# A change to a kernel

A Trainium2 kernel in raw Bass. Each change is traced through the code before it is run; then its result is given, and at the end why.

## The inputs

The reference program's inputs, by name, type and shape:

~~~text
x: float32 [4, 512, 512]
ctx_1024: float32 [4, 512, 256]
L0_attn_wq: float32 [512, 512]
L0_attn_wk: float32 [512, 512]
L0_attn_wv: float32 [512, 512]
L0_attn_wo: float32 [512, 512]
L0_attn_fq1_w: float32 [32, 32]
L0_attn_fq1_b: float32 [32]
L0_attn_fq2_w: float32 [32, 32]
L0_attn_fq2_b: float32 [32]
L0_attn_fk1_w: float32 [32, 32]
L0_attn_fk1_b: float32 [32]
L0_attn_fk2_w: float32 [32, 32]
L0_attn_fk2_b: float32 [32]
L0_attn_norm_w: float32 [32]
L0_xattn_in_proj_w: float32 [512, 256]
L0_xattn_conv_w: float32 [512, 1, 4]
L0_xattn_conv_b: float32 [512]
L0_xattn_x_proj_w: float32 [48, 512]
L0_xattn_dt_proj_w: float32 [512, 16]
L0_xattn_dt_proj_b: float32 [512]
L0_xattn_A_log: float32 [512, 16]
L0_xattn_D: float32 [512]
L0_ffn_gate_w: float32 [2048, 512]
L0_ffn_gate_b: float32 [2048]
L0_ffn_val_w: float32 [2048, 512]
L0_ffn_val_b: float32 [2048]
L0_ffn_out_w: float32 [512, 2048]
L0_ffn_out_b: float32 [512]
~~~

## The kernel

This version passes the check below. Parts that the changes do not touch are left out, as marked.

~~~python
from contextlib import ExitStack
import concourse.bass as bass
from concourse import mybir
fp32 = mybir.dt.float32
bf16 = mybir.dt.bfloat16
fp8 = mybir.dt.float8e4
ALU = mybir.AluOpType
ACT = mybir.ActivationFunctionType
AX = mybir.AxisListType
P = 128
BATCH, L, D = 4, 512, 512
CTX = 256
HEADS, DK = 16, 32
GROUPS = HEADS * DK // P
HPG = P // DK
TT = L // P
KT = D // P
N = 16
RANK = 16
TAPS = 4
# ... lines 21 to 24 left out
WPC = WCH // 3
SCALE = DK ** -0.5
# ... lines 27 to 30 left out
UNITS = 2 * N
TOTAL = BATCH * UNITS
W_IN, W_MISC, W_ATTN = 16 * 9, 16 * 9, 16 * 4
SETUP_V = 15
class Signal:
    def __init__(self, ctx, nc, name, per_row):
        self.sem = ctx.enter_context(nc.semaphore(name))
        self.per_row = per_row
    def at(self, b, n=None):
        return self.sem, b * self.per_row + (self.per_row if n is None else n)
class Banks:
    def __init__(self, ctx, nc, name, count, products):
        self.banks = [ctx.enter_context(nc.psum_tensor(f"{name}{k}", [P, 512], fp32)) for k in range(count)]
        self.full_sem = [ctx.enter_context(nc.semaphore(f"{name}{k}_full")) for k in range(count)]
        self.drained_sem = [ctx.enter_context(nc.semaphore(f"{name}{k}_drained")) for k in range(count)]
        self.place, self.order = {}, [key for key, _ in products]
        used, last = [0] * count, [-1] * count
        for i, (key, allowed) in enumerate(products):
            k = min(allowed, key=lambda k: last[k])
            assert key not in self.place
            self.place[key] = (k, used[k])
            used[k] += 1
            last[k] = i
        self.emitted = 0
    def begin(self, *key):
        assert self.order[self.emitted] == key, (self.order[self.emitted], key)
        self.emitted += 1
    def bank(self, *key):
        return self.banks[self.place[key][0]]
    def full(self, *key):
        return self.full_sem[self.place[key][0]]
    def drained(self, *key):
        return self.drained_sem[self.place[key][0]]
    def free_at(self, *key):
        k, r = self.place[key]
        return self.drained_sem[k], r
    def full_at(self, *key):
        k, r = self.place[key]
        return self.full_sem[k], r + 1
    def drained_at(self, *key):
        k, r = self.place[key]
        return self.drained_sem[k], r + 1
    def all_full_at(self, *keys):
        last = {}
        for key in keys:
            k, r = self.place[key]
            last[k] = max(last.get(k, -1), r)
        return [(self.full_sem[k], r + 1) for k, r in last.items()]
    def all_drained_at(self, *keys):
        last = {}
        for key in keys:
            k, r = self.place[key]
            last[k] = max(last.get(k, -1), r)
        return [(self.drained_sem[k], r + 1) for k, r in last.items()]
def quarters(half):
    return (2 * half, 2 * half + 1)
def front_products(b):
    return [(b, "xin", e) for e in range(KT)] + [(b, "xdbl")]
def attention_products(b):
    out = []
    for g in range(GROUPS):
        out += [(b, m, g) for m in ("q1", "q2", "k1", "k2")]
        if g + 1 < GROUPS:
            out += [(b, "q", g + 1)]
        if g:
            out += [(b, "ms", g - 1)]
        if b + 1 < BATCH and g == 2:
            out += [(b + 1, "dt", 0), (b + 1, "dt", 1)]
        out += [(b, "kfT", g), (b, "S", g, 0), (b, "S", g, 1), (b, "kv", g)]
        if g + 1 < GROUPS:
            out += [(b, "k", g + 1)]
        out += [(b, "o", g), (b, "S", g, 2), (b, "S", g, 3)]
        if g + 1 < GROUPS:
            out += [(b, "v", g + 1)]
        if b == 0 and g == 1:
            out += [(0, "gsum")]
    return out
def ffn_products(f, b):
    out = [(f, "rT")] + [(f, "xqT", k) for k in range(KT)]
    for t in range(TT):
        for c in range(HC):
            out += [(f, "G", t, c), (f, "V", t, c)]
            if t == TT - 1 and b is not None and b + 1 < BATCH:
                out += [(b + 1, "xin", c)]
            if t and c in (1, 2):
                out += [(f, "hT", t - 1, j) for j in quarters(c - 1)]
        if t:
# ... lines 118 to 136 stand in the diff
        out += on(every, [(f, "yT", t) for t in range(TT)])
        out += on(every, ffn_products(f, b if b < BATCH else None))
        if b < BATCH:
            out += on(every, [(b, "q", 0), (b, "k", 0)])
        out += on(every, [(f, "hT", TT - 1, j) for j in quarters(0)])
        if b + 1 < BATCH:
# ... lines 143 to 149 stand in the diff
    return out
FIRST_POINTS = [("r", i) for i in range(4)] + [("a", g, i) for g in range(GROUPS) for i in range(7)]
LATER_POINTS = ([("r", i) for i in range(8)]
                + [("f", t, i) for t in range(TT) for i in range(2 if t else 3)]
                + [("a", g, i) for g in range(GROUPS) for i in (0, 2, 4, 6)][:-1])
assert len(FIRST_POINTS) == len(LATER_POINTS) == UNITS
# ... lines 156 to 161 stand in the diff
def decoder_layer(nc, x, ctxT, wqT, wkT, wvT, woT, fmaps, fbias, normw, inT, convw, convb, xpT, dtpT, dtb, alog,
                  dskip, wffn, ffbias, outb, ident, ident16, id96, causal, headones, out, parts):
    ctx = ExitStack()
    with ctx:
        def sb(name, shape, dt=fp32):
            return ctx.enter_context(nc.sbuf_tensor(name, shape, dt))
        def signal(name, per_row):
            return Signal(ctx, nc, name, per_row)
        def once(name):
            return ctx.enter_context(nc.semaphore(name))
        WQ, WK, WV, WO = (sb(n, [P, KT, D]) for n in ("WQ", "WK", "WV", "WO"))
        FM = sb("FM", [P, 4, P])
        FB = sb("FB", [P, 4])
# ... lines 175 to 177 left out
        CW = sb("CW", [P, KT, TAPS])
        CB = sb("CB", [P, KT])
        WXP = sb("WXP", [P, KT, 2 * N + RANK])
        WDT = sb("WDT", [2 * N + RANK, D])
        DTB = sb("DTB", [P, KT])
        ACOL = sb("ACOL", [P, KT, N])
        DSK = sb("DSK", [P, KT])
        W8 = sb("W8", [P, WCH, 1024], fp8)
        BROW = sb("BROW", [P, HID], bf16)
        RP = sb("RP", [P, TT, 2, 64], bf16)
# ... lines 188 to 191 left out
        IDF = sb("IDF", [P, P])
        IDB = sb("IDB", [P, P], bf16)
        ID96 = sb("ID96", [96, 32], bf16)
        CAUSAL = sb("CAUSAL", [P, P])
        HONES = sb("HONES", [P, P])
        BIAS = sb("BIAS", [P, HID // 64])
        BREST = sb("BREST", [P, HID // 64])
        BPART = sb("BPART", [P, 3, HID // 64], bf16)
        EPSC = sb("EPSC", [P, 1])
        MAGICC = sb("MAGICC", [P, 1])
        MAGICN = sb("MAGICN", [P, 1])
        SHIFTC = sb("SHIFTC", [P, 1])
        ONEC = sb("ONEC", [P, 1])
        XBC = sb("XBC", [2 * N + RANK, L])
# ... lines 206 to 215 stand in the diff
        XNT = sb("XNT", [P, KT, L])
        OT = sb("OT", [P, KT, L])
        ARENA = sb("ARENA", [P, 6144])
        CT = X1[:, 0:CTX // P, :]
        DECAY, decay_before, turn = [], [], 0
        for u in range(TOTAL):
            point = (LATER_POINTS if u >= UNITS else FIRST_POINTS)[u % UNITS]
            if point in (("f", 1, 0), ("f", 1, 1)):
                DECAY.append(("OT", point[2]))
            else:
                DECAY.append(("DEC", turn % 4))
                turn += 1
            decay_before.append(max((m for m in range(u) if DECAY[m] == DECAY[u]), default=None))
# ... lines 229 to 237 left out
        KFN = part(3072, 512).rearrange("p (c d) -> p c d", c=TT)
        V = [part(3584 + 512 * i, 512).rearrange("p (c d) -> p c d", c=TT) for i in range(2)]
        ST = [part(4608 + 512 * i, 512) for i in range(2)]
        BCR = X1[0:32, 2, :]
        BC2 = X1[0:32, 3, 0:L // 2].bitcast(bf16)
# ... lines 243 to 245 left out
        Z = part(0, 2048).rearrange("p (t d) -> p t d", t=TT)
        KVB = part(5632, 384).rearrange("p (c d) -> p c d", c=3)
        XQT = part(1024, 1024, bf16).rearrange("p (k t) -> p k t", k=KT)
        G = [part(2048 + 512 * i, 512) for i in range(2)]
        HT = part(3072, 1024, bf16).rearrange("p (k t) -> p k t", k=HK)
# ... lines 251 to 265 left out
        RSTD = sb("RSTD", [P, TT])
        NMR = sb("NMR", [P, TT])
        AMX = sb("AMX", [P, TT])
        AMC = sb("AMC", [P, TT])
        RIN = sb("RIN", [P, TT])
        SXQ = sb("SXQ", [P, TT])
        SDQ = sb("SDQ", [P, 2, TT])
        RSC = sb("RSC", [P, TT, 2])
        RS2 = sb("RS2", [P, TT, 2])
        RS3 = sb("RS3", [P, TT, 2])
        HAM = sb("HAM", [P, 5, TT])
        SHO = sb("SHO", [P, TT])
        ABS = sb("ABS", [P, WCH])
        ASUM = sb("ASUM", [P, 3])
# ... lines 280 to 287 stand in the diff
        w_attn = once("w_attn")
        bias_parts = once("bias_parts")
        parts_stored = once("parts_stored")
        brow_loaded = once("brow_loaded")
        w_misc = once("w_misc")
        x_loaded = signal("x_loaded", 16)
        xb_loaded = signal("xb_loaded", 16)
        ctx_loaded = signal("ctx_loaded", 16)
        out_stored = signal("out_stored", 16 * TT)
        setup_v = once("setup_v")
        setup_a = once("setup_a")
        w_abs = [once(f"w_abs{i}") for i in range(len(ABS_STAGE))]
# ... lines 300 to 302 left out
        tern_done = once("tern_done")
        gam_step = once("gam_step")
        tap_done = signal("tap_done", KT)
        conv_step = signal("conv_step", KT * (TAPS - 2))
        u_ready = signal("u_ready", KT)
        split_step = signal("split_step", 5)
        bc_parts = signal("bc_parts", 1)
        dt_raw = signal("dt_raw", KT)
        ex_ready = signal("ex_ready", KT)
        series_ready = signal("series_ready", KT)
        ln_ready = signal("ln_ready", KT)
        sp_step = signal("sp_step", 3 * KT)
# ... lines 315 to 321 stand in the diff
        da_ready = signal("da_ready", UNITS)
        b_bcast = signal("b_bcast", UNITS)
        dbu_done = signal("dbu_done", UNITS)
        scan_done = signal("scan_done", UNITS)
        hc_done = signal("hc_done", UNITS)
        y_summed = signal("y_summed", UNITS)
        ln_stats = [signal(f"ln{i}_stats", 2 * TT) for i in range(3)]
        ln_log = [signal(f"ln{i}_log", 1) for i in range(3)]
        ln_rstd = [signal(f"ln{i}_rstd", 1) for i in range(3)]
        nmr_step = signal("nmr_step", 1)
        xn_ready = signal("xn_ready", TT)
        kv_step = signal("kv_step", GROUPS)
        kv_ready = signal("kv_ready", GROUPS)
# ... lines 335 to 341 stand in the diff
        rp_step = signal("rp_step", 5)
        h_step = signal("h_step", 6 * TT)
        hr_ready = signal("hr_ready", 2 * TT)
        bias_added = signal("bias_added", 1)
        block = ctx.enter_context(nc.Block())
        @block.sync
        def _(sp):
            def context(b):
                sp.dma_start(CT, ctxT[b].rearrange("(k p) t -> p k t", p=P)).then_inc(ctx_loaded.sem, 16)
            def c_row(u):
                b, _, n = unit(u)
                if u % UNITS == 0:
                    sp.wait_ge(*c_stored.at(b))
                if u >= 3:
                    sp.wait_ge(*hc_done.at(0, u - 2))
                sp.dma_start(CROW[u % 3][:, :], c_rows[b, n].partition_broadcast(P)).then_inc(c_loaded[u % 3].sem, 16)
            def store_c(b):
                sp.wait_ge(*R.drained_at(b, "xdbl"))
                sp.dma_start(c_rows[b], XBC[N:2 * N, :]).then_inc(c_stored.sem, 16)
# ... lines 361 to 381 left out
            for dst, src in ((WIN[:, :, :], inT.rearrange("(k p) n -> p k n", p=P)),
                             (CW[:, :, :], convw), (CB[:, :], convb),
                             (WXP[:, :, :], xpT.rearrange("(k p) n -> p k n", p=P)),
                             (WDT[2 * N:, :], dtpT), (DTB[:, :], dtb), (ACOL[:, :, :], alog), (DSK[:, :], dskip),
# ... lines 386 to 388 left out
            for dst, src in ((IDF[:, :], ident), (IDB[:, :], ident16), (CAUSAL[:, :], causal),
# ... lines 390 to 425 left out
            for b in range(1, BATCH):
                f = b - 1
                sp.wait_ge(*R.full_at(f, "o", GROUPS - 1))
                sp.dma_start(XB, x[b].rearrange("(t p) d -> p t d", p=P)).then_inc(xb_loaded.sem, 16)
                for j in range(UNITS):
# ... lines 431 to 440 left out
                    if b * UNITS + j + 3 < TOTAL:
# ... lines 442 to 448 left out
        def _(pe):
            def product(key, terms, ready=()):
# ... lines 451 to 453 left out
                for n, (o, lhs, rhs, start) in enumerate(terms):
                    last = pe.matmul(o, lhs, rhs, start=start, stop=n == len(terms) - 1)
                last.then_inc(R.full(*key), 1)
# ... lines 457 to 463 left out
            def xdbl(b):
                key = (b, "xdbl")
                product(key, over_k(R.bank(*key)[0:2 * N + RANK, :], [(WXP[:, k, :], U[:, k, :]) for k in range(KT)]),
                        [u_ready.at(b)])
            def step_size(b, e):
                key = (b, "dt", e)
                product(key, over_k(R.bank(*key)[:, :], [(WDT[2 * N:, e * P:(e + 1) * P], XBC[2 * N:, :])]),
                        [R.drained_at(b, "xdbl")])
            def transposes(key, source, ready):
# ... lines 473 to 476 left out
                for i in range(KT):
                    last = pe.transpose(o[:, i * P:(i + 1) * P], source(i), IDF[:, :])
                last.then_inc(R.full(*key), 1)
# ... lines 480 to 486 left out
            def v(b, g):
# ... lines 488 to 491 left out
                for t in range(TT):
                    for k in range(KT):
                        last = pe.matmul(o[:, t * P:(t + 1) * P], XNT[:, k, t * P:(t + 1) * P],
                                         WV[:, k, g * P:(g + 1) * P], start=k == 0, stop=k == KT - 1)
                last.then_inc(R.full(*key), 1)
# ... lines 497 to 502 left out
            def kv(b, g):
# ... lines 504 to 508 left out
                for c in range(TT - 1):
                    last = pe.matmul(o[:, c * P:(c + 1) * P], KFN[:, c, :], V[(g + 1) % 2][:, c, :], start=True, stop=True)
                last.then_inc(R.full(*key), 1)
            def scores(b, g, h):
# ... lines 513 to 518 left out
                for c in range(TT):
                    last = pe.matmul(o[:, c * P:(c + 1) * P], KF[rows, c * P:(c + 1) * P],
                                     QF[rows, c * P:(c + 1) * P], start=True, stop=True)
                last.then_inc(R.full(*key), 1)
            def attend(b, g, pair):
                key = (b, "o", g)
                o = R.bank(*key)
                if pair == 0:
# ... lines 527 to 529 left out
                    for c in range(1, TT):
                        pe.matmul(o[:, c * P:(c + 1) * P], KVB[:, c - 1, :], QF[:, c * P:(c + 1) * P],
                                  start=c == 1, stop=False, skip_group_check=True)
# ... lines 533 to 535 left out
                for c in range(TT):
                    for h in heads:
                        rows = slice(DK * h, DK * (h + 1))
                        last = pe.matmul(o[rows, c * P:(c + 1) * P], V[(g + 1) % 2][:, c, rows],
                                         ST[h % 2][:, c * P:(c + 1) * P], start=False, stop=True,
                                         skip_group_check=True)
                if pair:
                    last.then_inc(R.full(*key), 1)
            def mean_square(b, g):
                key = (b, "ms", g)
                product(key, over_k(R.bank(*key)[:, :], [(HONES[:, :], OT[:, g, :])]), [sq_ready.at(b, g + 1)])
            def project(b, t):
                key = (b, "wo", t)
                product(key, over_k(R.bank(*key)[:, :],
                                    [(OT[:, k, t * P:(t + 1) * P], WO[:, k, :]) for k in range(KT)]),
                        [R.drained_at(b, "o", GROUPS - 1)])
            def mixer_T(b, t):
                transposes((b, "yT", t), lambda e: Z[:, e, t * P:(t + 1) * P], [yg_ready.at(b)])
            def spread_b(u):
                b, _, n = unit(u)
                if u >= 2:
                    pe.wait_ge(*dbu_done.at(0, u - 1))
                if u % UNITS == 0:
# ... lines 559 to 586 stand in the diff
                R.begin(*key)
                pe.wait_ge(*R.free_at(*key))
                pe.wait_ge(*rp_step.at(f))
                for t in range(TT):
                    last = pe.transpose(o[:, t * P:(t + 1) * P], RP[:, t, :, :].rearrange("p g r -> p (g r)"),
                                        IDB[:, :])
                last.then_inc(R.full(*key), 1)
            def rows_T(f, k):
                transposes((f, "xqT", k), lambda t: OT[:, t, k * P:(k + 1) * P], [xr_ready.at(f)])
            def up(f, t, c):
                if t == 0 and c == 0:
                    pe.wait_ge(brow_loaded, 16 * 6)
                    for r in R.all_drained_at((f, "rT"), *((f, "xqT", k) for k in range(KT))):
                        pe.wait_ge(*r)
                for i, m in enumerate(("G", "V")):
# ... lines 602 to 607 left out
                    for k in range(KT):
                        w = W8[:, WPC * i + 2 * k + c // 2, (c % 2) * 512:(c % 2) * 512 + 512]
                        last = pe.matmul(o, XQT[:, k, t * P:(t + 1) * P], w, start=False, stop=k == KT - 1)
                    last.then_inc(R.full(*key), 1)
# ... lines 612 to 614 left out
            def down(f, t):
# ... lines 616 to 620 left out
                pe.matmul(o[:, 0:2], ZROW[:, :], ZROW[:, 0:2], start=True, stop=False,
                          skip_group_check=True)
                for k in range(HK):
                    last = pe.matmul(o, HT[:, k, :], W8[:, 2 * WPC + k // 2, (k % 2) * 512:(k % 2) * 512 + 512],
                                     start=False, stop=k == HK - 1, skip_group_check=True)
                last.then_inc(R.full(*key), 1)
            def attention(b):
                for g in range(GROUPS):
                    more = g + 1 < GROUPS
# ... lines 630 to 677 left out
                v(0, 0)
                units(0, "r", 2)
                for e in range(KT):
                    xin(1, e)
                units(0, "r", 3)
                xdbl(1)
                pe.wait_ge(setup_v, SETUP_V)
                attention(0)
            def step(b, f):
                new = b is not None
                front = new and b + 1 < BATCH
                mean_square(f, GROUPS - 1)
                if new:
# ... lines 691 to 698 stand in the diff
                    units(b, "r", 1)
                    units(b, "r", 2)
                    for k in range(KT):
# ... lines 702 to 709 stand in the diff
                units(b, "r", 6)
                scales_T(f)
                for k in range(KT):
                    rows_T(f, k)
                units(b, "r", 7)
                for t in range(TT):
                    for c in range(HC):
                        up(f, t, c)
                        if t == TT - 1 and front:
                            xin(b + 1, c)
                        if t and c in (1, 2):
                            for j in quarters(c - 1):
                                hidden_T(f, t - 1, j)
# ... lines 723 to 746 left out
        def _(act):
            def drain(key, dst, src):
                act.wait_ge(*R.full_at(*key))
                act.activation(dst, src, ACT.Copy).then_inc(R.drained(*key), 1)
            def tap(b, e):
# ... lines 752 to 754 left out
                act.activation(U[:, e, :], R.bank(b, "xin", e)[:, :], ACT.Identity, bias=CB[:, e:e + 1],
                               scale=CW[:, e, TAPS - 1:TAPS]).then_inc(tap_done.sem, 1)
            def silu_u(b, e):
                act.wait_ge(*R.drained_at(b, "xin", e))
                act.activation(U[:, e, :], U[:, e, :], ACT.Silu).then_inc(u_ready.sem, 1)
            def rstd(b, i):
# ... lines 761 to 763 left out
                act.activation(RSTD[:, :], LNV[:, :], ACT.Exp, scale=-0.5).then_inc(ln_rstd[i].sem, 1)
            def step_size(b, e):
# ... lines 766 to 773 left out
                act.activation(ex, ex, ACT.Exp, scale=-1.0).then_inc(ex_ready.sem, 1)
            def logs(b, e):
                if b:
                    act.wait_ge(*dbu_done.at(b - 1, N * (e // 2 + 1)))
                act.wait_ge(*ex_ready.at(b, e + 1))
                act.activation(DU[:, e, :], EXS[e], ACT.Square, bias=SHIFTC[:, :], scale=THIRD_ROOT)\
                   .then_inc(series_ready.sem, 1)
                act.activation(LOGS[e], EXS[e], ACT.Ln, bias=ONEC[:, :]).then_inc(ln_ready.sem, 1)
            def decay(u):
                b, h, n = unit(u)
                act.wait_ge(*dt_ready.at(b, 2 * h + 2))
                if DECAY[u][0] == "OT":
                    act.wait_ge(*ot_zeroed.at(b - 1))
                elif decay_before[u] is not None:
                    act.wait_ge(*scan_done.at(0, decay_before[u] + 1))
                to = decay_of(u)
                for i in range(2):
# ... lines 791 to 806 stand in the diff
                    return
# ... lines 808 to 817 stand in the diff
                    for m in tern_at(j - 1):
                        ternary(m)
            def values(b, g):
                drain((b, "v", g), V[(g + 1) % 2].rearrange("p c d -> p (c d)"), R.bank(b, "v", g)[:, :])
            def first_factor(b, g, i):
                name, dst = (("q1", T1), ("k1", T2))[i]
                act.wait_ge(*R.full_at(b, name, g))
                act.activation(dst, R.bank(b, name, g)[:, :], ACT.Identity, bias=FB[:, 2:3] if i else FBS[:, :],
                               scale=1.0 if i else SCALE).then_inc(R.drained(b, name, g), 1)
            def square(b, g):
                act.wait_ge(*R.full_at(b, "o", g))
                act.activation(OT[:, g, :], R.bank(b, "o", g)[:, :], ACT.Square).then_inc(sq_ready.sem, 1)
            def rms(b, g):
                key = (b, "ms", g)
                act.wait_ge(*R.full_at(*key))
                act.activation(OT[:, g, :], R.bank(*key)[:, :], ACT.Ln, bias=EPSC[:, :], scale=1.0 / DK)\
                   .then_inc(R.drained(*key), 1)
                act.wait_ge(*R.drained_at(*key))
                act.activation(OT[:, g, :], OT[:, g, :], ACT.Exp, scale=-0.5).then_inc(rms_ready.sem, 1)
            def gate_z(b, t):
                act.wait_ge(*nmr_step.at(b, 1))
                act.activation(Z[:, t, :], X1[:, t, :], ACT.Silu, bias=NMR[:, t:t + 1],
                               scale=RSTD[:, t:t + 1]).then_inc(sz_ready.sem, 1)
# ... lines 841 to 845 left out
            def integers(key, dst):
                act.wait_ge(*R.full_at(*key))
                act.activation(dst, R.bank(*key)[:, :], ACT.Identity, bias=MAGICN[:, :])\
# ... lines 849 to 852 left out
            def gate(f, t, c):
# ... lines 854 to 857 left out
                act.activation(G[n % 2], R.bank(f, "G", t, c)[:, :], ACT.Silu, scale=SDQ[:, 0, t:t + 1])\
                   .then_inc(R.drained(f, "G", t, c), 1)
            def round_rows(f):
                act.wait_ge(*q_step.at(f, 4))
                for t in range(TT):
                    act.activation(OT[:, t, :], OT[:, t, :], ACT.Identity, bias=MAGICC[:, :], scale=SXQ[:, t:t + 1])\
                       .then_inc(xr_ready.sem, 1)
            def round_hidden(f, t):
                act.wait_ge(*h_step.at(f, 6 * (t + 1)))
                for half in range(2):
                    h = hidden_half(t, half)
                    act.activation(h, h, ACT.Identity, bias=MAGICC[:, :], scale=HAM[:, 3, t:t + 1])\
                       .then_inc(hr_ready.sem, 1)
            def ternary(j):
# ... lines 872 to 874 left out
                act.activation(W8[:, j, :], TERN_STAGE[tern_buffer(j)], ACT.Identity, bias=MAGICN[:, :],
# ... lines 876 to 890 left out
            def x_proj(b):
                drain((b, "xdbl"), XBC[:, :], R.bank(b, "xdbl")[0:2 * N + RANK, :])
            def attention(b, f):
                for g in range(GROUPS):
                    more = g + 1 < GROUPS
# ... lines 896 to 923 left out
                square(b, GROUPS - 1)
            def first_row():
                tap(0, 0)
                tap(0, 1)
                tap(0, 2)
                silu_u(0, 0)
                tap(0, 3)
                for e in range(1, KT):
                    silu_u(0, e)
                x_proj(0)
                exp_and_log()
                rstd(0, 0)
                step_size(0, 0)
                for e in range(1, KT):
                    step_size(0, e)
                    logs(0, e - 1)
# ... lines 940 to 947 stand in the diff
                units(0, "r", 1)
                values(0, 0)
                units(0, "r", 2)
                for e in range(KT):
                    tap(1, e)
                units(0, "r", 3)
# ... lines 954 to 959 stand in the diff
                new = b is not None
                front = new and b + 1 < BATCH
                rms(f, GROUPS - 1)
                if new:
                    units(b, "r", 0)
                    for e in (2, 3):
                        step_size(b, e)
                    units(b, "r", 1)
                    rstd(b, 0)
# ... lines 969 to 976 stand in the diff
                exp_and_log()
                if new:
                    normed_columns(b)
                units(b, "r", 3)
                units(b, "r", 4)
                units(b, "r", 5)
# ... lines 983 to 989 stand in the diff
                units(b, "r", 7)
                rows_T(f)
                if new:
                    for i in (10, 11, 12):
                        decay(b * UNITS + i)
                    act.preload_act_table_set("silu_and_others")
                for t in range(TT):
                    for c in range(HC):
                        gate(f, t, c)
                        if t == TT - 1 and front:
                            tap(b + 1, c)
                        if t and c in (1, 2):
                            for j in quarters(c - 1):
                                hidden_T(f, t - 1, j)
                        if t == TT - 1 and front and c:
                            silu_u(b + 1, c - 1)
                    if new:
                        round_hidden(f, t)
                        if t == 1:
                            exp_and_log()
                            for i in (13, 14, 15, 16):
                                decay(b * UNITS + i)
# ... lines 1012 to 1017 stand in the diff
                    decay(b * UNITS + 17)
                    decay(b * UNITS + 18)
                for j in quarters(0):
                    hidden_T(f, TT - 1, j)
                if front:
                    x_proj(b + 1)
                for j in quarters(1):
                    hidden_T(f, TT - 1, j)
                if new:
                    values(b, 0)
                    attention(b, f)
            act.wait_ge(w_in, W_IN)
            exp_and_log()
            act.activation(ACOL[:, :, :], ACOL[:, :, :], ACT.Exp).then_inc(setup_a, 1)
            act.wait_ge(setup_v, 5)
            first_row()
            for b in range(1, BATCH):
                step(b, b - 1)
            step(None, BATCH - 1)
        @block.gpsimd
        def _(pool):
            def bias(f):
                pool.wait_ge(*xn2_ready.at(f))
                pool.tensor_tensor(X2[:, :, :], X2[:, :, :], OUTB[:, :].unsqueeze(1).broadcast_to([P, TT, D]),
                                   ALU.add).then_inc(bias_added.sem, 1)
# ... lines 1043 to 1051 stand in the diff
                    bias(u // UNITS - 1)
            bias(BATCH - 1)
        @block.vector
        def _(dve):
            def setup():
                done = 0
                def step(ins, hold=True):
                    nonlocal done
                    done += 1
                    ins.then_inc(setup_v, 1)
                    if hold:
                        dve.wait_ge(setup_v, done)
                step(dve.memset(EPSC[:, :], EPS), False)
# ... lines 1065 to 1073 left out
                step(dve.tensor_scalar(ACOL[:, :, :], ACOL[:, :, :], -1.0, None, ALU.mult), False)
# ... lines 1075 to 1089 left out
            def more_setup(step):
                dve.wait_ge(w_misc, W_MISC)
                step(dve.tensor_scalar(FBS[:, :], FB[:, 0:1], SCALE, None, ALU.mult), False)
                dve.wait_ge(w_attn, W_ATTN)
                step(dve.tensor_scalar(WO[:, :, :], WO[:, :, :], NW[:, 0:1], None, ALU.mult), False)
                step(dve.memset(ZROW[:, :], 0.0), False)
            def flat(a):
                return a[:, :, :].rearrange("p a b -> p (a b)")
# ... lines 1098 to 1104 left out
            def normed(b, i, src, ready):
                dve.wait_ge(*ln_rstd[i].at(b))
                dst = src if i == 0 else OT
                for t in range(TT):
                    dve.tensor_scalar(dst[:, t, :], src[:, t, :], MV[:, t, 0:1], RSTD[:, t:t + 1],
                                      ALU.subtract, ALU.mult).then_inc(ready.sem, 1)
            def conv(b, e):
                dve.wait_ge(*tap_done.at(b, e + 1))
                x_in = R.bank(b, "xin", e)
                for s in range(1, TAPS):
                    if s > 1:
                        dve.wait_ge(*conv_step.at(b, e * (TAPS - 2) + s - 1))
                    ins = dve.scalar_tensor_tensor(U[:, e, s:], x_in[:, 0:L - s], CW[:, e, TAPS - 1 - s:TAPS - s],
                                                   U[:, e, s:], ALU.mult, ALU.add)
# ... lines 1119 to 1132 left out
            def softplus(b, e):
                ex, s, lg = EXS[e], DU[:, e, :], LOGS[e]
                dve.wait_ge(*series_ready.at(b, e + 1))
                dve.scalar_tensor_tensor(s, s, 1.0 - 0.75 ** 2 / 3, ex, ALU.add, ALU.mult).then_inc(sp_step.sem, 1)
                dve.wait_ge(*ln_ready.at(b, e + 1))
                dve.scalar_tensor_tensor(lg, ex, SMALL, lg, ALU.is_lt, ALU.add).then_inc(sp_step.sem, 1)
                dve.wait_ge(*sp_step.at(b, 3 * e + 2))
                dve.tensor_tensor(s, s, lg, ALU.min).then_inc(sp_step.sem, 1)
                dve.wait_ge(*sp_step.at(b, 3 * e + 3))
                dve.wait_ge(*R.drained_at(b, "dt", e))
                dve.tensor_tensor(DT[:, e, :], DT[:, e, :], s, ALU.add).then_inc(dt_ready.sem, 1)
                dve.wait_ge(*dt_ready.at(b, e + 1))
                dve.tensor_tensor(s, DT[:, e, :], U[:, e, :], ALU.mult).then_inc(du_ready.sem, 1)
            def inputs_b(u):
# ... lines 1147 to 1161 stand in the diff
                if u is None:
                    return
                scan(u)
                if u + 1 < TOTAL:
                    inputs_b(u + 1)
                if b == 0:
                    if u == 14:
                        absolute_sums()
                    if u == 17:
                        ternary_scales()
                    for m in tern_at(u):
                        ternary(m)
            def feature(b, g, i):
# ... lines 1175 to 1177 left out
                dve.scalar_tensor_tensor(dst, R.bank(b, two, g)[:, :], FB[:, bias:bias + 1], t, ALU.add, ALU.mult)\
                   .then_inc(R.drained(b, two, g), 1)
            def states(b, g):
                dve.wait_ge(*R.full_at(b, "kv", g))
                kv = R.bank(b, "kv", g)[:, 0:3 * P].rearrange("p (c d) -> p c d", c=TT - 1)
                dve.tensor_tensor(KVB, kv, HONES[:, :].unsqueeze(1).broadcast_to([P, TT - 1, P]), ALU.mult)\
                   .then_inc(R.drained(b, "kv", g), 1)
                dve.wait_ge(*R.drained_at(b, "kv", g))
                dve.tensor_tensor(KVB[:, 1, :], KVB[:, 1, :], KVB[:, 0, :], ALU.add).then_inc(kv_step.sem, 1)
                dve.wait_ge(*kv_step.at(b, g + 1))
                dve.tensor_tensor(KVB[:, 2, :], KVB[:, 2, :], KVB[:, 1, :], ALU.add).then_inc(kv_ready.sem, 1)
            def masked(b, g, c):
                dve.wait_ge(*R.full_at(b, "S", g, c))
                dve.tensor_tensor(ST[c % 2].rearrange("p (h q) -> p h q", h=HPG),
                                  R.bank(b, "S", g, c)[:, :].rearrange("p (h q) -> p h q", h=HPG),
                                  CAUSAL[:, :].unsqueeze(1).broadcast_to([P, HPG, P]), ALU.mult)\
                   .then_inc(R.drained(b, "S", g, c), 1)
            def head_norm(b, g):
                dve.wait_ge(*rms_ready.at(b, g + 1))
                dve.tensor_tensor(OT[:, g, :], R.bank(b, "o", g)[:, :], OT[:, g, :], ALU.mult)\
                   .then_inc(R.drained(b, "o", g), 1)
            def row_scales(f):
# ... lines 1200 to 1207 left out
                dve.tensor_scalar(SXQ[:, :], RIN[:, :], 127.0, None, ALU.mult).then_inc(q_step.sem, 1)
                dve.wait_ge(*q_step.at(f, 4))
                for i in range(2):
                    dve.tensor_scalar(SDQ[:, i, :], AMC[:, :], GA127[:, i:i + 1], None, ALU.mult)\
                       .then_inc(q_step.sem, 1)
                    dve.tensor_scalar(RSC[:, :, i], SXQ[:, :], GAI[:, i:i + 1], None, ALU.mult)\
# ... lines 1214 to 1227 left out
            def gated(f, t, c):
# ... lines 1229 to 1234 left out
                dve.scalar_tensor_tensor(h, R.bank(f, "V", t, c)[:, :],
                                         SDQ[:, 1, t:t + 1], G[(t * HC + c) % 2], ALU.mult, ALU.mult)\
# ... lines 1237 to 1242 left out
            def hidden_scales(f, t):
# ... lines 1244 to 1250 left out
                dve.tensor_scalar(SHO[:, t:t + 1], HAM[:, 1, t:t + 1], GA127[:, 2:3], None, ALU.mult)\
                   .then_inc(h_step.sem, 1)
                dve.wait_ge(*h_step.at(f, s + 5))
                dve.tensor_scalar(HAM[:, 3, t:t + 1], HAM[:, 2, t:t + 1], 127.0, None, ALU.mult)\
                   .then_inc(h_step.sem, 1)
            def round_hidden(f, t):
                dve.wait_ge(*h_step.at(f, 6 * (t + 1)))
                for half in range(2):
                    h = hidden_half(t, half)
                    dve.tensor_scalar(h, h, HAM[:, 3, t:t + 1], MAGIC, ALU.mult, ALU.add).then_inc(hr_ready.sem, 1)
            def result(f, t):
# ... lines 1262 to 1264 left out
                dve.scalar_tensor_tensor(X2[:, t, :], R.bank(f, "O", t)[:, :], SHO[:, t:t + 1], X2[:, t, :],
                                         ALU.mult, ALU.add).then_inc(R.drained(f, "O", t), 1)
            def absolute_sums():
                dve.wait_ge(abs_done, WCH)
                dve.tensor_reduce(ASUM[:, :], ABS[:, :].rearrange("p (w c) -> p w c", w=3), AX.X, ALU.add)\
                   .then_inc(gam_step, 1)
            def ternary_scales():
                dve.wait_ge(*R.full_at(0, "gsum"))
                dve.tensor_scalar(GAM[:, :], R.bank(0, "gsum")[:, 0:3], 1.0 / (HID * D), 1e-5, ALU.mult, ALU.max)\
# ... lines 1274 to 1276 left out
                dve.tensor_scalar(GA127[:, :], GAM[:, :], 1.0 / 127, None, ALU.mult).then_inc(gam_step, 1)
                dve.wait_ge(gam_step, 3)
            def ternary(j):
                src, w = TERN_STAGE[tern_buffer(j)], j // WPC
                loads = sum(tern_buffer(m) == tern_buffer(j) for m in range(j + 1))
                dve.wait_ge(w_tern[tern_buffer(j)], 16 * loads)
                dve.tensor_scalar(src, src, GAI[:, w:w + 1], MAGIC, ALU.mult, ALU.add).then_inc(tern_step, 1)
                dve.wait_ge(tern_step, 2 * j + 1)
                dve.tensor_scalar(src, src, MAGIC - 1.0, MAGIC + 1.0, ALU.max, ALU.min).then_inc(tern_step, 1)
            def residual(f, t):
                dve.wait_ge(*R.full_at(f, "wo", t))
                if t == 0:
                    dve.wait_ge(*x_loaded.at(f))
                dve.tensor_tensor(X1[:, t, :], R.bank(f, "wo", t)[:, :], X1[:, t, :], ALU.add)\
                   .then_inc(R.drained(f, "wo", t), 1)
            def gate_shift(f):
                dve.wait_ge(*ln_rstd[1].at(f))
                dve.scalar_tensor_tensor(NMR[:, :], MV[:, :, 0], -1.0, RSTD[:, :], ALU.mult, ALU.mult)\
# ... lines 1295 to 1302 stand in the diff
                    dve.wait_ge(*out_stored.at(f - 1))
                dve.tensor_tensor(X2[:, t, :], R.bank(f, "yT", t)[:, :], X1[:, t, :], ALU.add)\
                   .then_inc(R.drained(f, "yT", t), 1)
            def rows_norm(b):
                dve.wait_ge(*xb_loaded.at(b))
                for t in range(TT):
                    sums(b, 0, XB, t)
                aggregate(b, 0)
            def attention(b):
                for g in range(GROUPS):
                    feature(b, g, 0)
                    units(b, "a", g, 0)
                    feature(b, g, 1)
# ... lines 1316 to 1353 left out
            def step(b, f):
# ... lines 1355 to 1357 left out
                head_norm(f, GROUPS - 1)
# ... lines 1359 to 1430 left out
def kernel(**inputs):
# ... lines 1432 to 1436 left out
    at = {k[8:]: v for k, v in a.items() if k.startswith("L0_attn_")}
# ... lines 1438 to 1470 left out
    args["out"] = nc.dram_tensor("out_dram", (BATCH, L, D), fp32, kind="ExternalOutput").ap()
# ... lines 1472 to 1474 left out
~~~

## The check

Each version is built for the chip and then run in the instruction-level simulator with its race detector on. The run must end, and the outputs must be finite and agree with the reference within bounds. A version can fail by a data race, a semaphore race, a deadlock, NaN or inf, wrong values, a read of memory that it has not written, or a refusal by the build. The simulator fills memory that was never written with NaN and refuses most reads of bytes that still belong to an earlier tile.

## Change 1, to the kernel above

~~~diff
--- before.py
+++ after.py
@@ -118,19 +118,19 @@
             out += [(f, "O", t - 1)]
     return out
 def all_products():
-    every, three, last = (0, 1, 2, 3), (0, 1, 2), (3,)
+    every, five, last = (0, 1, 2, 3, 4, 5), (0, 1, 2, 3, 4), (5,)
     def on(banks, keys):
         return [(key, banks) for key in keys]
     def attention(b):
-        return [(key, last if key[1] == "o" else three) for key in attention_products(b)]
+        return [(key, last if key[1] == "o" else five) for key in attention_products(b)]
     out = on(every, front_products(0) + [(0, "dt", e) for e in range(KT)] + [(0, "xnT", k) for k in range(KT)])
-    out += on(three, [(0, "q", 0), (0, "k", 0), (0, "v", 0)] + front_products(1))
+    out += on(five, [(0, "q", 0), (0, "k", 0), (0, "v", 0)] + front_products(1))
     out += attention(0)
     for b in range(1, BATCH + 1):
         f = b - 1
-        out += on(three, [(f, "ms", GROUPS - 1)])
+        out += on(five, [(f, "ms", GROUPS - 1)])
         if b < BATCH:
-            out += on(three, [(b, "dt", 2), (b, "dt", 3)])
+            out += on(five, [(b, "dt", 2), (b, "dt", 3)])
         out += on(every, [(f, "wo", t) for t in range(TT)])
         if b < BATCH:
             out += on(every, [(b, "xnT", k) for k in range(KT)])
@@ -143,7 +143,7 @@
             out += on(every, [(b + 1, "xdbl")])
         out += on(every, [(f, "hT", TT - 1, j) for j in quarters(1)])
         if b < BATCH:
-            out += on(three, [(b, "v", 0)])
+            out += on(five, [(b, "v", 0)])
         out += on(every, [(f, "O", TT - 1)])
         if b < BATCH:
             out += attention(b)
@@ -156,6 +156,8 @@
 UNIT_AT = [{p: b * UNITS + j for j, p in enumerate(LATER_POINTS if b else FIRST_POINTS)} for b in range(BATCH)]
 def unit_at(b, point):
     return None if b is None else UNIT_AT[b].get(point)
+def accumulator(u):
+    return u // N % 3
 def unit(u):
     b, j = divmod(u, UNITS)
     return b, j // N, j % N
@@ -206,10 +208,10 @@
         DT = sb("DT", [P, KT, L])
         DU = sb("DU", [P, KT, L])
         BC3 = [sb(f"BC3{i}", [96, L], bf16) for i in range(2)]
-        YACC = sb("YACC", [P, KT, L])
+        ACC = [sb(f"ACC{i}", [P, 2, L]) for i in range(3)]
         U = sb("U", [P, KT, L])
         DEC = [sb(f"DEC{i}", [P, 2, L]) for i in range(4)]
-        W = [sb(f"W{i}", [P, 2, L]) for i in range(4)]
+        W = [sb(f"W{i}", [P, 2, L]) for i in range(3)]
         CROW = [sb(f"CROW{i}", [P, L]) for i in range(3)]
         X1 = sb("X1", [P, TT, D])
         X2 = sb("X2", [P, TT, D])
@@ -280,8 +282,7 @@
         GAM = sb("GAM", [P, 3])
         GAI = sb("GAI", [P, 3])
         GA127 = sb("GA127", [P, 3])
-        R = Banks(ctx, nc, "bank", 4, all_products())
-        Y = [ctx.enter_context(nc.psum_tensor(f"Y{i}", [P, 512], fp32)) for i in range(2)]
+        R = Banks(ctx, nc, "bank", 6, all_products())
         PB = [ctx.enter_context(nc.psum_tensor(f"PB{i}", [P, 512], fp32)) for i in range(2)]
         c_rows = nc.dram_tensor("c_rows", (BATCH, N, L), fp32).ap()
         w_in = once("w_in")
@@ -315,7 +316,6 @@
         dt_ready = signal("dt_ready", KT)
         du_ready = signal("du_ready", KT)
         y_init = signal("y_init", KT)
-        y_copied = signal("y_copied", KT)
         ot_zeroed = signal("ot_zeroed", 1)
         c_stored = signal("c_stored", 16)
         c_loaded = [signal(f"c_loaded{i}", 0) for i in range(3)]
@@ -335,7 +335,7 @@
         sq_ready = signal("sq_ready", GROUPS)
         rms_ready = signal("rms_ready", GROUPS)
         sz_ready = signal("sz_ready", TT)
-        yg_ready = signal("yg_ready", 1)
+        yg_ready = signal("yg_ready", 2)
         xn2_ready = signal("xn2_ready", TT)
         q_step = signal("q_step", 8)
         xr_ready = signal("xr_ready", 4)
@@ -559,28 +559,12 @@
                     pe.wait_ge(*bc_parts.at(b))
                 pe.matmul(PB[u % 2][:, :], ID96[:, n:n + 1].broadcast_to([96, P]), BC3[b % 2][:, :],
                           start=True, stop=True).then_inc(b_bcast.sem, 1)
-            def sum_outputs(u):
-                b, h, n = unit(u)
-                pe.wait_ge(*hc_done.at(0, u + 1))
-                if n == 0 and u:
-                    pe.wait_ge(*y_copied.at(0, 2 * (u // N)))
-                for i in range(2):
-                    last = pe.matmul(Y[i][:, :], IDF[:, :], W[u % 4][:, i, :], start=n == 0, stop=n == N - 1,
-                                     skip_group_check=True)
-                last.then_inc(y_summed.sem, 1)
-                if n == 12:
-                    pe.wait_ge(*y_init.at(b))
-                    for i in range(2):
-                        pe.matmul(Y[i][:, :], IDF[:, :], YACC[:, 2 * h + i, :], start=False, stop=False,
-                                  skip_group_check=True)
             def units(b, *point):
                 u = unit_at(b, point)
                 if u is None:
                     return
                 if u + 2 < TOTAL:
                     spread_b(u + 2)
-                if u >= 2:
-                    sum_outputs(u - 2)
             def scales_T(f):
                 key = (f, "rT")
                 o = R.bank(*key)[:, :].bitcast(bf16)
@@ -691,8 +675,6 @@
                     step_size(b, 2)
                     step_size(b, 3)
                     units(b, "r", 0)
-                else:
-                    sum_outputs(TOTAL - 2)
                 for t in range(TT):
                     project(f, t)
                 if new:
@@ -702,8 +684,6 @@
                         normed_T(b, k)
                     units(b, "r", 3)
                     units(b, "r", 4)
-                else:
-                    sum_outputs(TOTAL - 1)
                 for t in range(TT):
                     mixer_T(f, t)
                 units(b, "r", 5)
@@ -791,16 +771,13 @@
                     e = 2 * h + i
                     last = act.activation(to[:, i, 1:], DT[:, e, 1:], ACT.Exp, scale=ACOL[:, e, n:n + 1])
                 last.then_inc(da_ready.sem, 1)
-            def skip_term(b):
-                if b:
+            def skip_term(b, h):
+                if h and b:
                     act.wait_ge(*yg_ready.at(b - 1))
-                for e in range(KT):
-                    act.activation(YACC[:, e, :], U[:, e, :], ACT.Identity, scale=DSK[:, e:e + 1])\
+                for i in range(2):
+                    e = 2 * h + i
+                    act.activation(ACC[(2 * b + h) % 3][:, i, :], U[:, e, :], ACT.Identity, scale=DSK[:, e:e + 1])\
                        .then_inc(y_init.sem, 1)
-            def copy_outputs(b, h):
-                act.wait_ge(*y_summed.at(b, N * (h + 1)))
-                for i in range(2):
-                    act.activation(YACC[:, 2 * h + i, :], Y[i][:, :], ACT.Copy).then_inc(y_copied.sem, 1)
             def units(b, *point):
                 u = unit_at(b, point)
                 if u is None:
@@ -808,10 +785,6 @@
                 j = u % UNITS
                 if u + 2 < TOTAL:
                     decay(u + 2)
-                if j == 17:
-                    copy_outputs(b, 0)
-                if j == 1 and b:
-                    copy_outputs(b - 1, 1)
                 if b == 0:
                     for i in abs_at(j):
                         abs_sums(i)
@@ -940,8 +913,9 @@
                 logs(0, KT - 1)
                 decay(0)
                 decay(1)
+                skip_term(0, 0)
                 normed_columns(0)
-                skip_term(0)
+                skip_term(0, 1)
                 units(0, "r", 0)
                 act.wait_ge(setup_v, SETUP_V)
                 projections(0)
@@ -954,6 +928,7 @@
                 for e in range(KT):
                     silu_u(1, e)
                 exp_and_log()
+                skip_term(1, 0)
                 x_proj(1)
                 attention(0, None)
             def step(b, f):
@@ -969,8 +944,6 @@
                     for e in (2, 3):
                         logs(b, e)
                     units(b, "r", 2)
-                else:
-                    copy_outputs(f, 1)
                 rstd(f, 1)
                 for t in range(TT):
                     gate_z(f, t)
@@ -983,7 +956,7 @@
                 rstd(f, 2)
                 units(b, "r", 6)
                 if new:
-                    skip_term(b)
+                    skip_term(b, 1)
                 else:
                     act.preload_act_table_set("silu_and_others")
                 round_rows(f)
@@ -1012,6 +985,7 @@
                             act.preload_act_table_set("silu_and_others")
                 if front:
                     silu_u(b + 1, KT - 1)
+                    skip_term(b + 1, 0)
                 if new:
                     projections(b)
                     exp_and_log()
@@ -1043,9 +1017,17 @@
             def outputs_c(u):
                 pool.wait_ge(*scan_done.at(0, u + 1))
                 pool.wait_ge(*c_loaded[u % 3].at(0, 16 * (u // 3 + 1)))
-                w = W[u % 4][:, :, :]
+                w = W[u % 3][:, :, :]
                 pool.tensor_tensor(w, w, CROW[u % 3][:, :].unsqueeze(1).broadcast_to([P, 2, L]), ALU.mult)\
                     .then_inc(hc_done.sem, 1)
+                b, h, n = unit(u)
+                acc = ACC[accumulator(u)][:, :, :]
+                pool.wait_ge(*hc_done.at(0, u + 1))
+                if n == 0:
+                    pool.wait_ge(*y_init.at(b, 2 * h + 2))
+                else:
+                    pool.wait_ge(*y_summed.at(0, u))
+                pool.tensor_tensor(acc, acc, w, ALU.add).then_inc(y_summed.sem, 1)
             for u in range(TOTAL):
                 outputs_c(u)
                 if u >= UNITS and u % UNITS == 7:
@@ -1147,15 +1129,15 @@
                 b, h, n = unit(u)
                 dve.wait_ge(*b_bcast.at(0, u + 1))
                 dve.wait_ge(*du_ready.at(b, 2 * h + 2))
-                if u >= 4:
-                    dve.wait_ge(*y_summed.at(0, u - 3))
-                dve.tensor_tensor(W[u % 4][:, :, :], DU[:, 2 * h:2 * h + 2, :],
+                if u >= 3:
+                    dve.wait_ge(*y_summed.at(0, u - 2))
+                dve.tensor_tensor(W[u % 3][:, :, :], DU[:, 2 * h:2 * h + 2, :],
                                   PB[u % 2][:, :].unsqueeze(1).broadcast_to([P, 2, L]), ALU.mult)\
                    .then_inc(dbu_done.sem, 1)
             def scan(u):
                 dve.wait_ge(*dbu_done.at(0, u + 1))
                 dve.wait_ge(*da_ready.at(0, u + 1))
-                w = flat(W[u % 4])
+                w = flat(W[u % 3])
                 dve.tensor_tensor_scan(w, flat(decay_of(u)), w, 0.0, ALU.mult, ALU.add).then_inc(scan_done.sem, 1)
             def units(b, *point):
                 u = unit_at(b, point)
@@ -1295,8 +1277,10 @@
                    .then_inc(nmr_step.sem, 1)
             def gate_mixer(f):
                 dve.wait_ge(*sz_ready.at(f))
-                dve.wait_ge(*y_copied.at(f))
-                dve.tensor_tensor(Z, YACC[:, :, :], Z, ALU.mult).then_inc(yg_ready.sem, 1)
+                dve.wait_ge(*y_summed.at(f))
+                for h in range(2):
+                    dve.tensor_tensor(Z[:, 2 * h:2 * h + 2, :], ACC[(2 * f + h) % 3][:, :, :], Z[:, 2 * h:2 * h + 2, :],
+                                      ALU.mult).then_inc(yg_ready.sem, 1)
             def add_mixer(f, t):
                 dve.wait_ge(*R.full_at(f, "yT", t))
                 if t == 0 and f:
~~~

### Trace

1. The hunks, in order.
- `all_products`: the pool grows from banks 0-3 to banks 0-5. `three` becomes `five` (0-4), and `last` becomes bank 5.
- `v` products also move to `five`.
- New `accumulator(u)` = u // 16 % 3.
- `YACC` [P,4,512] becomes three `ACC` [P,2,512]; `W` goes from 4 slots to 3.
- `R` takes 6 banks and the two `Y` banks go.
- `y_copied` goes; `yg_ready` becomes 2 per row.
- PE: `sum_outputs` and its calls go.
- ACT: `skip_term(b, h)` writes one half; `copy_outputs` goes; the calls move.
- Pool: `outputs_c` now also adds `w` into `ACC`, incrementing `y_summed`.
- DVE: `inputs_b` and `scan` use W[u % 3]; `gate_mixer` runs in two halves.

2. Space. `YACC` held 8192 bytes per partition and `ACC` holds 3 x 4096 = 12288. `W` falls from 16384 to 12288. The net change is zero. PSUM has 6 + 2 (`PB`) = 8 banks of 2 KiB, which is the whole PSUM. This closes.

3. Banks. Can a product be emitted in another order than listed? `begin` checks `order[emitted]`, and the key order is unchanged. Free, full and drained counts all come from `place`. The long-lived "o" product sits in bank 5, and while it is open all other attention products use 0-4. With `every`, a product can land in bank 5, but "o" then waits on its `free_at`, and the earlier drains precede it in program order. Lists such as `all_drained_at` pick the largest use per bank, so they adapt. Some buffers might have been protected only by the old bank reuse. ST[0] is a visible one: `masked` with c=2 waits for S 2, which PE issues after `attend` pair 0. Matmuls complete in program order, so that one does not need the bank. Lines for other buffers are left out.

4. W slots. Unit u=3 rewrites W[0]. DVE waits `y_summed.at(0, u - 2)` = 1, which Pool posts after adding unit 0. For u=50 the wait is 48, i.e. unit 47 has been added. For u=127 it is 125, i.e. unit 124. Pool reads W[u%3] after `scan_done` u+1. It multiplies in place, waits `hc_done.at(0, u + 1)` on its own result, then adds. This closes for both write-after-read and read-after-write.

5. ACC chain on Pool. For u=1, `y_summed.at(0, 1)` waits for the first add. For u=16 (h=1, n=0) the slot is 1 and the wait is `y_init.at(0, 4)` = 4. For u=32 the slot is 2 and the wait is 4+2 = 6, posted by `skip_term(1, 0)`. For u=48 the slot is 0 and the wait is 8. ACT increments run (0,0), (0,1), (1,0), (1,1), two each, so the counts name the right halves. Pool operands are all SBUF fp32, hence legal.

6. ACC reuse. Is `skip_term(b, 0)` unguarded for reuse, since its wait is only `if h and b`? Half index 2b+h reuses the slot of 2b+h-3. For (1,1), index 3, the earlier user is index 0, row 0. The wait `yg_ready.at(0)` = 2 covers both gates. For (2,0), index 4, the earlier user is index 1, row 0 half 1. ACT already waited for 2 in `skip_term(1, 1)` earlier in step(1). For (3,0), index 6, the earlier user is index 3, covered by `yg_ready.at(1)` = 4 in `skip_term(2, 1)`. The suspicion closes on those waits.

7. Gate. `gate_mixer(f)` waits `y_summed.at(f)` = 32(f+1), so every add of the row is complete. Its two writes go to disjoint halves of Z. `mixer_T` waits `yg_ready.at(b)` = 2(b+1), so both halves are in.

8. Deadlock. Unit 48 on Pool needs `skip_term(1, 1)`, which needs `gate_mixer(0)`, whose own wait on `y_summed` asks for units 0-31. ACT issues that skip before `units(b, "r", 7)`, while unit 48 is point 16 of the row. Unit 32 needs `skip_term(1, 0)`, issued in the first row before `attention(0, None)`. No cycle appears. The removed `y_copied` waits have no remaining reader in the printed lines.

9. The moved reads of U. `skip_term(0, 0)` and `skip_term(0, 1)` follow `x_proj(0)`. That drain waits for full xdbl, and PE emitted xdbl after `[u_ready.at(b)]`. ACT therefore knows that its own Silu writes of U have landed. The old `skip_term(b)` in `step` came after x_proj(b) as well.

10. Does the same hold for `skip_term(1, 0)`? The ACT stream is now:
`units(0, "r", 3)`; `silu_u(1, 0)` to `silu_u(1, 3)`; `exp_and_log()`; `skip_term(1, 0)`; `x_proj(1)`.
`silu_u(1, 0)` and `silu_u(1, 1)` write U[:,0,:] and U[:,1,:] and post `u_ready` 5 and 6. `skip_term(1, 0)` reads those two rows. With h = 0 the test `if h and b` is false, so it has no wait. The covering wait, full xdbl inside `x_proj(1)`, comes after the read.

11. Can a wait between the writes and the read cover them? `silu_u(1, 1)`, `silu_u(1, 2)` and `silu_u(1, 3)` wait for `drained_at(1, "xin", e)`, which the convolution on DVE posts. In the printed part `conv` waits for `tap_done` and `conv_step`, neither of which follows a Silu of row 1. `exp_and_log` is a table preload by its use, though its body is not printed. Only PE's xdbl product visibly consumes `u_ready` of row 1, and ACT has not yet waited on it.

12. Is ACT's own order enough? The Trainium skill's VectorE page says the DRAIN does not make a same-engine read-after-write safe, and reports a ScalarE accumulator output read stale by the next op. It also says one intervening DVE op removes the measured staleness, and two Silus do lie between here. That is a hardware timing observation, not an ordering by semaphore. The kernel orders such pairs by explicit waits: `rms` waits its own `drained_at` between Ln and Exp, `softplus` waits `sp_step` even for `s` written two instructions earlier, and the new Pool code waits `hc_done`. A detector that needs a semaphore path between write and read finds none here.

13. Later rows. In `step`, `skip_term(b + 1, 0)` directly follows `silu_u(b + 1, KT - 1)` and precedes `x_proj(b + 1)`. It reads U rows 0 and 1, written at c=1 and c=2. Intervening `gate` and `hidden_T` waits could order some of it through PE bank waits, depending on placement. The first-row case in step 10 does not have even those.

14. Values. The seed is dskip times U, then 16 adds per half in fp32. This replaces the PE identity sum with the same terms, so the values agree if U is settled. Every ACC byte is written by ACT before the first Pool read.

15. Weighing. Slots, counts, space and deadlock close. The open place is the read of U in `skip_term(1, 0)`, with no wait after the Silu that wrote it on ACT. It is met in the first row, whatever the schedule. The doubt is whether the detector accepts ACT's FIFO order with instructions in between. The forecast is a data race on U between `silu_u(1, 0)` / `silu_u(1, 1)` and `skip_term(1, 0)`.

Verdict before the run: it fails with a data race (chance of passing: 38 in 100).

### Result

The version failed with a data race.

~~~text
RaceCondition: Single-core race (core 0)
READ(U) without proper synchronization with prior op WRITE(U) which is Activation instruction #66, but this READ is only synchronized with Activation instructions through #64.
Prior Instruction I-4735 : ACT Activation wait:S[bank4_drained]>=3 out=[dt.float32@U_set:[[2048, 128], [1, 512]]] in=[dt.float32@U_set:[[2048, 128], [1, 512]], 0, 1, 0] func=ActivationFunctionType.Silu  update:S[u_ready]++1
Current Instruction I-4743 : ACT Activation out=[dt.float32@ACC2_set:[[1024, 128], [1, 512]]] in=[dt.float32@U_set:[[2048, 128], [1, 512]], 0, dt.float32@DSK_set:[[4, 128], [1, 1]], 0] func=ActivationFunctionType.Identity  update:S[y_init]++1
~~~

## Trying a fix

Step 10 found this fault. I-4735, Activation #66, is a row 1 Silu written by `silu_u` into U; I-4743 is the Identity in `skip_term(1, 0)` writing ACC2. It carries no wait and is synchronized only through #64; `u_ready` must be awaited. Placed in `skip_term`, the wait reaches step 13's call too.

~~~diff
--- before.py
+++ after.py
@@ -773,4 +773,5 @@
                 last.then_inc(da_ready.sem, 1)
             def skip_term(b, h):
+                act.wait_ge(*u_ready.at(b))
                 if h and b:
                     act.wait_ge(*yg_ready.at(b - 1))
~~~

Every call of `skip_term` follows all four Silus of its row, so waiting for 4, 8, 12 or 16 on `u_ready` orders the reads and cannot deadlock. No increment of the row stays uncounted, and the next row's come after the wait. No space or bank changes. The remaining risk is a second race hidden by this one, likely in left-out code that relied on four banks or on PE's removed waits. Chance of passing: 75 in 100.

The patched version passed the check.

The run confirms the missing wait as the fault; the patched version was not run on a chip. The patch cures it and keeps the whole change. "`u_ready` must be awaited" is too strong: calling `skip_term(1, 0)` after `x_proj(1)` would also order the read. The full-row wait asks slightly more than needed, since half 0 reads only U rows 0 and 1. The second race that the try allowed for, a guess at left-out lines, did not appear.

## Why change 1 failed

The rule comes from the message: order on the ScalarE queue does not synchronize a read with an earlier write. Before the change, each `skip_term` call came after `x_proj` of its row, whose drain waits for the xdbl product that PE issues after `u_ready.at(b)`. Chip harm is unclear: the Trainium skill's VectorE page measures stale same-engine reads by the next op, but at least two Silus lie between here.

The trace in hindsight. The forecast was right. Steps 10 and 11 decided it and hold. The result settles step 15's doubt: the checker does not accept ACT queue order, even with instructions between. Step 15's "with no wait after the Silu that wrote it" is too broad: the later Silus carry waits on `drained_at`, as step 11 lists, but none of them visibly depends on a Silu of row 1. Step 11 guessed at the unprinted body of `exp_and_log`, and step 3 leaned on unprinted waits and buffer lines; the patched version supports the bank and buffer changes in the simulator. Whether step 13's later-row reads raced in the failing version stays unproven, since that run stopped earlier; the patched version has the new wait there too.

To carry over. When a read is moved ahead of the instruction whose wait covered it, look for another semaphore wait before the read that can be met only after the write has completed, even when both are on the same ScalarE queue. A wait that merely stands between the two does not count.
